# Pacing of the indirect DMAs on the GpSimd queue in the feed-forward projection (token scatter and early row gather)

A Trainium2 kernel in raw Bass, reviewed for correctness before it was run.

## The reference

~~~python
import numpy as np
import jax
import jax.numpy as jnp
def _softmax(x, axis=-1):
    return jax.nn.softmax(x, axis=axis)
def _gelu(x):
    return jax.nn.gelu(x, approximate=True)
def _silu(x):
    return jax.nn.silu(x)
def _sigmoid(x):
    return jax.nn.sigmoid(x)
def _layernorm(x, axis=-1, eps=1e-05):
    m = jnp.mean(x, axis=axis, keepdims=True)
    v = jnp.var(x, axis=axis, keepdims=True)
    return (x - m) / jnp.sqrt(v + eps)
def _scatter_add(tgt, idx, src, axis=0):
    return tgt.at[idx].add(src)
def _segment_sum(src, seg, n):
    return jax.ops.segment_sum(src, seg, n)
kernel_name = 'mk_macaron_d1_jaxref_r4_93890f'
def setup_inputs(seed: int=0):
    np.random.seed(seed)
    _w = jnp.asarray
    def _L0_attn_setup():
        import math
        import jax, jax.numpy as jnp
        import numpy as np
        D_HIDDEN = 256
        NB_HEADS = 16
        NUM_BUCKETS = 32
        MAX_DISTANCE = 128
        B, L = (2, 256)
        def _relative_position_bucket(relative_position, num_buckets=NUM_BUCKETS, max_distance=MAX_DISTANCE):
            n = -relative_position
            num_buckets = num_buckets // 2
            ret = (n < 0).astype(jnp.int32) * num_buckets
            n = jnp.abs(n)
            max_exact = num_buckets // 2
            is_small = n < max_exact
            val_if_large = max_exact + (jnp.log(jnp.maximum(n, 1).astype(jnp.float32) / max_exact) / math.log(max_distance / max_exact) * (num_buckets - max_exact)).astype(jnp.int32)
            val_if_large = jnp.minimum(val_if_large, num_buckets - 1)
            return ret + jnp.where(is_small, n, val_if_large)
        def layer_normalize(p):
            mean = jnp.mean(p, axis=-1, keepdims=True)
            st_dev = jnp.sqrt(jnp.mean((p - mean) ** 2, axis=-1, keepdims=True))
            return (p - mean) / st_dev
        def _encoder_block(x, Wq, bq, Wk, bk, Wv, bv, Wo, bo, rel_bias, W1, b1, W2, b2):
            d_batch, q_len, d = x.shape
            d_head = d // NB_HEADS
            q = x @ Wq.T + bq
            k = x @ Wk.T + bk
            v = x @ Wv.T + bv
            qm = q.reshape(d_batch * NB_HEADS, q_len, d_head)
            km = k.reshape(d_batch * NB_HEADS, q_len, d_head)
            vm = v.reshape(d_batch * NB_HEADS, q_len, d_head)
            att = jnp.einsum('nqd,nkd->nqk', qm, km)
            att = jax.nn.softmax(att, axis=-1)
            rel_pos = jnp.arange(q_len)[:, None] - jnp.arange(q_len)[None, :]
            buckets = _relative_position_bucket(rel_pos)
            single = rel_bias[buckets]
            batch_pos = jnp.transpose(jnp.tile(single, (1, 1, d_batch)), (2, 0, 1))
            att_out = jnp.einsum('nqk,nkd->nqd', att + batch_pos, vm)
            att_out = att_out.reshape(d_batch, q_len, d) @ Wo.T + bo
            att_block = layer_normalize(att_out + x)
            ff = (att_block @ W1.T + b1) @ W2.T + b2
            return layer_normalize(ff + att_block)
        key = jax.random.key(seed)
        ks = jax.random.split(key, 16)
        s = 1.0 / math.sqrt(D_HIDDEN)
        return {'x': jax.random.normal(ks[0], (B, L, D_HIDDEN), jnp.float32), 'Wq': jax.random.normal(ks[1], (D_HIDDEN, D_HIDDEN), jnp.float32) * s, 'bq': jax.random.normal(ks[2], (D_HIDDEN,), jnp.float32) * s, 'Wk': jax.random.normal(ks[3], (D_HIDDEN, D_HIDDEN), jnp.float32) * s, 'bk': jax.random.normal(ks[4], (D_HIDDEN,), jnp.float32) * s, 'Wv': jax.random.normal(ks[5], (D_HIDDEN, D_HIDDEN), jnp.float32) * s, 'bv': jax.random.normal(ks[6], (D_HIDDEN,), jnp.float32) * s, 'Wo': jax.random.normal(ks[7], (D_HIDDEN, D_HIDDEN), jnp.float32) * s, 'bo': jax.random.normal(ks[8], (D_HIDDEN,), jnp.float32) * s, 'rel_bias': jax.random.normal(ks[9], (NUM_BUCKETS, NB_HEADS), jnp.float32) * 0.02, 'W1': jax.random.normal(ks[10], (D_HIDDEN, D_HIDDEN), jnp.float32) * s, 'b1': jax.random.normal(ks[11], (D_HIDDEN,), jnp.float32) * s, 'W2': jax.random.normal(ks[12], (D_HIDDEN, D_HIDDEN), jnp.float32) * s, 'b2': jax.random.normal(ks[13], (D_HIDDEN,), jnp.float32) * s}
    _L0_attn_in = _L0_attn_setup()
    def _L0_ffn_setup():
        import jax, jax.numpy as jnp
        import numpy as np
        LATENT = 256
        LEAF_W = 64
        DEPTH = 4
        N_LEAVES = 2 ** DEPTH
        N_NODES = 2 ** DEPTH - 1
        B, S = (4, 512)
        def _fff_params(key, prefix):
            ks = jax.random.split(key, 4)
            d, h, l, n = (LATENT, LEAF_W, N_LEAVES, N_NODES)
            s_in = 1.0 / np.sqrt(d).astype(np.float32)
            s_h = 1.0 / np.sqrt(h).astype(np.float32)
            return {f'{prefix}_node_w': jax.random.normal(ks[0], (n, d), jnp.float32) * s_in, f'{prefix}_node_b': jax.random.normal(ks[1], (n,), jnp.float32) * s_in, f'{prefix}_w1': jax.random.normal(ks[2], (l, d, h), jnp.float32) * s_in, f'{prefix}_b1': jnp.zeros((l, h), jnp.float32), f'{prefix}_w2': jax.random.normal(ks[3], (l, h, d), jnp.float32) * s_h, f'{prefix}_b2': jnp.zeros((l, d), jnp.float32)}
        def _fff(x, node_w, node_b, w1, b1, w2, b2):
            Bx, Sx, D = x.shape
            xf = x.reshape(-1, D)
            N = xf.shape[0]
            cur = jnp.zeros((N,), jnp.int32)
            for _ in range(DEPTH):
                pw = node_w[cur]
                score = jnp.einsum('nd,nd->n', xf, pw) + node_b[cur]
                cur = 2 * cur + 1 + (score >= 0).astype(jnp.int32)
            leaf = cur - N_NODES
            sel = jax.nn.one_hot(leaf, N_LEAVES, dtype=xf.dtype)
            hidden_all = jax.nn.relu(jnp.einsum('nd,ldh->lnh', xf, w1) + b1[:, None, :])
            hidden = hidden_all * sel.T[:, :, None]
            out = jnp.einsum('lnh,lho->no', hidden, w2) + sel @ b2
            return out.reshape(Bx, Sx, D)
        key = jax.random.key(seed)
        kx, kq, kk, kv = jax.random.split(key, 4)
        inp = {'x': jax.random.normal(kx, (B, S, LATENT), jnp.float32)}
        inp.update(_fff_params(kq, 'q'))
        inp.update(_fff_params(kk, 'k'))
        inp.update(_fff_params(kv, 'v'))
        return inp
    _L0_ffn_in = _L0_ffn_setup()
    _d = {'L0_attn_x': _L0_attn_in['x'], 'L0_attn_Wq': _L0_attn_in['Wq'], 'L0_attn_bq': _L0_attn_in['bq'], 'L0_attn_Wk': _L0_attn_in['Wk'], 'L0_attn_bk': _L0_attn_in['bk'], 'L0_attn_Wv': _L0_attn_in['Wv'], 'L0_attn_bv': _L0_attn_in['bv'], 'L0_attn_Wo': _L0_attn_in['Wo'], 'L0_attn_bo': _L0_attn_in['bo'], 'L0_attn_rel_bias': _L0_attn_in['rel_bias'], 'L0_attn_W1': _L0_attn_in['W1'], 'L0_attn_b1': _L0_attn_in['b1'], 'L0_attn_W2': _L0_attn_in['W2'], 'L0_attn_b2': _L0_attn_in['b2'], 'L0_ffn_q_node_w': _L0_ffn_in['q_node_w'], 'L0_ffn_q_node_b': _L0_ffn_in['q_node_b'], 'L0_ffn_q_w1': _L0_ffn_in['q_w1'], 'L0_ffn_q_b1': _L0_ffn_in['q_b1'], 'L0_ffn_q_w2': _L0_ffn_in['q_w2'], 'L0_ffn_q_b2': _L0_ffn_in['q_b2'], 'L0_ffn_k_node_w': _L0_ffn_in['k_node_w'], 'L0_ffn_k_node_b': _L0_ffn_in['k_node_b'], 'L0_ffn_k_w1': _L0_ffn_in['k_w1'], 'L0_ffn_k_b1': _L0_ffn_in['k_b1'], 'L0_ffn_k_w2': _L0_ffn_in['k_w2'], 'L0_ffn_k_b2': _L0_ffn_in['k_b2'], 'L0_ffn_v_node_w': _L0_ffn_in['v_node_w'], 'L0_ffn_v_node_b': _L0_ffn_in['v_node_b'], 'L0_ffn_v_w1': _L0_ffn_in['v_w1'], 'L0_ffn_v_b1': _L0_ffn_in['v_b1'], 'L0_ffn_v_w2': _L0_ffn_in['v_w2'], 'L0_ffn_v_b2': _L0_ffn_in['v_b2']}
    _x0 = _d['L0_attn_x']
    _d['L0_attn_x'] = jax.random.normal(jax.random.fold_in(jax.random.key(seed), 1), (2, 2048, 256), dtype=_x0.dtype)
    del _x0
    return _d
def reference(L0_attn_x, L0_attn_Wq, L0_attn_bq, L0_attn_Wk, L0_attn_bk, L0_attn_Wv, L0_attn_bv, L0_attn_Wo, L0_attn_bo, L0_attn_rel_bias, L0_attn_W1, L0_attn_b1, L0_attn_W2, L0_attn_b2, L0_ffn_q_node_w, L0_ffn_q_node_b, L0_ffn_q_w1, L0_ffn_q_b1, L0_ffn_q_w2, L0_ffn_q_b2, L0_ffn_k_node_w, L0_ffn_k_node_b, L0_ffn_k_w1, L0_ffn_k_b1, L0_ffn_k_w2, L0_ffn_k_b2, L0_ffn_v_node_w, L0_ffn_v_node_b, L0_ffn_v_w1, L0_ffn_v_b1, L0_ffn_v_w2, L0_ffn_v_b2):
    def _L0_attn_ref(x, Wq, bq, Wk, bk, Wv, bv, Wo, bo, rel_bias, W1, b1, W2, b2):
        import math
        import jax, jax.numpy as jnp
        import numpy as np
        D_HIDDEN = 256
        NB_HEADS = 16
        NUM_BUCKETS = 32
        MAX_DISTANCE = 128
        B, L = (2, 256)
        def _relative_position_bucket(relative_position, num_buckets=NUM_BUCKETS, max_distance=MAX_DISTANCE):
            n = -relative_position
            num_buckets = num_buckets // 2
            ret = (n < 0).astype(jnp.int32) * num_buckets
            n = jnp.abs(n)
            max_exact = num_buckets // 2
            is_small = n < max_exact
            val_if_large = max_exact + (jnp.log(jnp.maximum(n, 1).astype(jnp.float32) / max_exact) / math.log(max_distance / max_exact) * (num_buckets - max_exact)).astype(jnp.int32)
            val_if_large = jnp.minimum(val_if_large, num_buckets - 1)
            return ret + jnp.where(is_small, n, val_if_large)
        def layer_normalize(p):
            mean = jnp.mean(p, axis=-1, keepdims=True)
            st_dev = jnp.sqrt(jnp.mean((p - mean) ** 2, axis=-1, keepdims=True))
            return (p - mean) / st_dev
        def _encoder_block(x, Wq, bq, Wk, bk, Wv, bv, Wo, bo, rel_bias, W1, b1, W2, b2):
            d_batch, q_len, d = x.shape
            d_head = d // NB_HEADS
            q = x @ Wq.T + bq
            k = x @ Wk.T + bk
            v = x @ Wv.T + bv
            qm = q.reshape(d_batch * NB_HEADS, q_len, d_head)
            km = k.reshape(d_batch * NB_HEADS, q_len, d_head)
            vm = v.reshape(d_batch * NB_HEADS, q_len, d_head)
            att = jnp.einsum('nqd,nkd->nqk', qm, km)
            att = jax.nn.softmax(att, axis=-1)
            rel_pos = jnp.arange(q_len)[:, None] - jnp.arange(q_len)[None, :]
            buckets = _relative_position_bucket(rel_pos)
            single = rel_bias[buckets]
            batch_pos = jnp.transpose(jnp.tile(single, (1, 1, d_batch)), (2, 0, 1))
            att_out = jnp.einsum('nqk,nkd->nqd', att + batch_pos, vm)
            att_out = att_out.reshape(d_batch, q_len, d) @ Wo.T + bo
            att_block = layer_normalize(att_out + x)
            ff = (att_block @ W1.T + b1) @ W2.T + b2
            return layer_normalize(ff + att_block)
        return _encoder_block(x, Wq, bq, Wk, bk, Wv, bv, Wo, bo, rel_bias, W1, b1, W2, b2)
    def _L0_ffn_ref(x, q_node_w, q_node_b, q_w1, q_b1, q_w2, q_b2, k_node_w, k_node_b, k_w1, k_b1, k_w2, k_b2, v_node_w, v_node_b, v_w1, v_b1, v_w2, v_b2):
        import jax, jax.numpy as jnp
        import numpy as np
        LATENT = 256
        LEAF_W = 64
        DEPTH = 4
        N_LEAVES = 2 ** DEPTH
        N_NODES = 2 ** DEPTH - 1
        B, S = (4, 512)
        def _fff_params(key, prefix):
            ks = jax.random.split(key, 4)
            d, h, l, n = (LATENT, LEAF_W, N_LEAVES, N_NODES)
            s_in = 1.0 / np.sqrt(d).astype(np.float32)
            s_h = 1.0 / np.sqrt(h).astype(np.float32)
            return {f'{prefix}_node_w': jax.random.normal(ks[0], (n, d), jnp.float32) * s_in, f'{prefix}_node_b': jax.random.normal(ks[1], (n,), jnp.float32) * s_in, f'{prefix}_w1': jax.random.normal(ks[2], (l, d, h), jnp.float32) * s_in, f'{prefix}_b1': jnp.zeros((l, h), jnp.float32), f'{prefix}_w2': jax.random.normal(ks[3], (l, h, d), jnp.float32) * s_h, f'{prefix}_b2': jnp.zeros((l, d), jnp.float32)}
        def _fff(x, node_w, node_b, w1, b1, w2, b2):
            Bx, Sx, D = x.shape
            xf = x.reshape(-1, D)
            N = xf.shape[0]
            cur = jnp.zeros((N,), jnp.int32)
            for _ in range(DEPTH):
                pw = node_w[cur]
                score = jnp.einsum('nd,nd->n', xf, pw) + node_b[cur]
                cur = 2 * cur + 1 + (score >= 0).astype(jnp.int32)
            leaf = cur - N_NODES
            sel = jax.nn.one_hot(leaf, N_LEAVES, dtype=xf.dtype)
            hidden_all = jax.nn.relu(jnp.einsum('nd,ldh->lnh', xf, w1) + b1[:, None, :])
            hidden = hidden_all * sel.T[:, :, None]
            out = jnp.einsum('lnh,lho->no', hidden, w2) + sel @ b2
            return out.reshape(Bx, Sx, D)
        q = _fff(x, q_node_w, q_node_b, q_w1, q_b1, q_w2, q_b2)
        k = _fff(x, k_node_w, k_node_b, k_w1, k_b1, k_w2, k_b2)
        v = _fff(x, v_node_w, v_node_b, v_w1, v_b1, v_w2, v_b2)
        scale = 1.0 / np.sqrt(LATENT).astype(np.float32)
        attn = jax.nn.softmax(jnp.einsum('bqd,bkd->bqk', q, k) * scale, axis=-1)
        return jnp.einsum('bqk,bkd->bqd', attn, v)
    x = L0_attn_x
    x = x + 0.5 * _L0_ffn_ref(_layernorm(x, axis=-1), L0_ffn_q_node_w, L0_ffn_q_node_b, L0_ffn_q_w1, L0_ffn_q_b1, L0_ffn_q_w2, L0_ffn_q_b2, L0_ffn_k_node_w, L0_ffn_k_node_b, L0_ffn_k_w1, L0_ffn_k_b1, L0_ffn_k_w2, L0_ffn_k_b2, L0_ffn_v_node_w, L0_ffn_v_node_b, L0_ffn_v_w1, L0_ffn_v_b1, L0_ffn_v_w2, L0_ffn_v_b2)
    x = x + _L0_attn_ref(_layernorm(x, axis=-1), L0_attn_Wq, L0_attn_bq, L0_attn_Wk, L0_attn_bk, L0_attn_Wv, L0_attn_bv, L0_attn_Wo, L0_attn_bo, L0_attn_rel_bias, L0_attn_W1, L0_attn_b1, L0_attn_W2, L0_attn_b2)
    x = x + 0.5 * _L0_ffn_ref(_layernorm(x, axis=-1), L0_ffn_q_node_w, L0_ffn_q_node_b, L0_ffn_q_w1, L0_ffn_q_b1, L0_ffn_q_w2, L0_ffn_q_b2, L0_ffn_k_node_w, L0_ffn_k_node_b, L0_ffn_k_w1, L0_ffn_k_b1, L0_ffn_k_w2, L0_ffn_k_b2, L0_ffn_v_node_w, L0_ffn_v_node_b, L0_ffn_v_w1, L0_ffn_v_b1, L0_ffn_v_w2, L0_ffn_v_b2)
    return x
_drawn_inputs = setup_inputs
def setup_inputs(seed=0):
    import zlib
    import numpy as np
    out = dict(_drawn_inputs(seed))
    spreads = {'L0_ffn_q_b1': (0.0, 0.8),
     'L0_ffn_q_b2': (0.0, 0.8),
     'L0_ffn_k_b1': (0.0, 0.8),
     'L0_ffn_k_b2': (0.0, 0.8),
     'L0_ffn_v_b1': (0.0, 0.439),
     'L0_ffn_v_b2': (0.0, 0.294)}
    factors = {'L0_ffn_q_node_w': 8.0,
     'L0_ffn_q_node_b': 8.0,
     'L0_ffn_q_w1': 8.0,
     'L0_ffn_q_w2': 8.0,
     'L0_ffn_k_node_w': 8.0,
     'L0_ffn_k_node_b': 8.0,
     'L0_ffn_k_w1': 8.0,
     'L0_ffn_k_w2': 8.0,
     'L0_ffn_v_node_b': 3.33}
    for name, (base, spread) in spreads.items():
        noise = np.random.default_rng([zlib.crc32(name.encode()), seed]).standard_normal(out[name].shape)
        drawn = base * np.exp(spread * noise) if base else spread * noise
        out[name] = jnp.asarray(drawn.astype(out[name].dtype))
    for name, factor in factors.items():
        out[name] = (out[name] * factor).astype(out[name].dtype)
    return out
~~~

## The kernel before

This version passed the check below.

Parts that the change does not touch are left out, as marked.

~~~python
from contextlib import ExitStack
import numpy as np
import concourse.bass as bass
from concourse import mybir
F32 = mybir.dt.float32
BF16 = mybir.dt.bfloat16
F32R = mybir.dt.float32r
I32 = mybir.dt.int32
ALU = mybir.AluOpType
ACT = mybir.ActivationFunctionType
AX_X = mybir.AxisListType.X
P = 128
B, S, D = 2, 2048, 256
N = B * S
C = D // P
TOK = 512
TILES = N // TOK
SUB = TOK // P
FF = 3
DEPTH, LEAF_W = 4, 64
LEAVES, NODES = 2 ** DEPTH, 2 ** DEPTH - 1
HID = LEAVES * LEAF_W
HC = HID // P
QT = S // P
SCALE = D ** -0.5
HEADS, DH = 16, 16
BLOCKS = B * HEADS
RC = D // DH
ROWS = P * RC
TERMS = 3
QKROWS = TERMS * DH
PARTS = 2
BUCKETS, TABLE = 32, 512
BIAS = 3
PASSES = [(0, 0), (1, 0), (0, 1)]
ORDER = (1, 2, 0)
GROUP = 4
SEG = N // P + LEAVES - 1
SEGS = -(-SEG // GROUP) * GROUP
EPS = 1e-5
Q_PART = [0, 1, 0]
K_PART = [0, 0, 1]
def norm_stats(nc, dve, x, stats, mv, pad, t, ln_moments):
    for s in range(SUB):
        last = nc.vector.bn_stats(stats[:, s, :], x[:, s, :])
    last.then_inc(ln_moments, 1)
    dve.wait_ge(ln_moments, 2 * t + 1)
    nc.vector.memset(pad[:, :], 0.0)
    for s in range(SUB):
        last = nc.vector.bn_aggr(mv[:, s, :], stats[:, s, :])
    last.then_inc(ln_moments, 1)
def norm_apply(nc, dve, x, xn, mv, std, t, ln_std, ln_rstd, xn_ready):
    dve.wait_ge(ln_std, t + 1)
    nc.vector.reciprocal(std[:, :], std[:, :]).then_inc(ln_rstd, 1)
    dve.wait_ge(ln_rstd, t + 1)
    for s in range(SUB):
        last = nc.vector.tensor_scalar(xn[:, s, :], x[:, s, :], mv[:, s, 0:1], std[:, s:s + 1],
                                       ALU.subtract, ALU.mult)
    last.then_inc(xn_ready, 1)
def transpose_tile(nc, rows, out, ident):
    for c in range(C):
        for s in range(SUB):
            last = nc.tensor.transpose(out[:, c, s * P:(s + 1) * P], rows[:, s, c * P:(c + 1) * P], ident[:, :])
    return last
def rows_of(dram, t):
    return dram[bass.ds(t * TOK, TOK), :].rearrange("(s p) d -> p s d", p=P)
def fff_project(nc, tag, sem, x_in, w, slots, k1T, v0, xs_d, ys_d, fill):
    GT = N // P
    WB, XB, YB = 4, 3, 2
    W1C = LEAF_W + 1
    LW = C * W1C + D
    FL = FF * LEAVES
    NT = FF * SEG
    PAD = LEAVES // 2
    with ExitStack() as ctx:
        def sb(name, shape, dt=F32):
            return ctx.enter_context(nc.sbuf_tensor(f"{name}_{tag}", shape, dt))
        def ps(name, shape):
            return ctx.enter_context(nc.psum_tensor(f"{name}_{tag}", shape, F32))
        ident = sb("ident", [P, P])
        tri = sb("tri", [P, P], BF16)
        onesb = sb("onesb", [P, P], BF16)
        node_w = sb("node_w", [P, C, FF * NODES])
        node_b = sb("node_b", [FF * NODES, 1])
        path = sb("path", [P, FL], BF16)
        marks = sb("marks", [LEAVES, SEGS, LEAVES])
        leaf_no = sb("leaf_no", [LEAVES, 1])
        b1 = sb("b1", [LEAVES, FF, W1C])
        eps = sb("eps", [P, 1])
        xn = sb("xn", [P, GT, D])
        xT = sb("xT", [P, C, TOK])
        stats = sb("stats", [P, SUB, 6])
        mv = sb("mv", [P, 2, SUB, 2])
        std = sb("std", [P, 2, SUB])
        shift = sb("shift", [P, 2, SUB])
        rightT = sb("rightT", [P, 2, TOK], BF16)
        sel = sb("sel", [P, GT * FF, LEAVES], BF16)
        before = sb("before", [P, 2, SUB, FL], BF16)
        rank_of = sb("rank_of", [P, SUB * FF, LEAVES])
        rank = sb("rank", [P, GT * FF])
        whole = sb("whole", [P, 2, FL], I32)
        ends = sb("ends", [P, 2, FF, PAD + LEAVES])
        start_of = sb("start_of", [P, GT, LEAVES])
        start = sb("start", [P, GT])
        behind = sb("behind", [LEAVES, SEGS, LEAVES])
        owner = sb("owner", [LEAVES, SEGS])
        owned = sb("owned", [LEAVES, FF, SEGS])
        leaf_at = sb("leaf_at", [1, FF, SEGS], I32)
        bias1 = sb("bias1", [W1C, FF, SEGS])
        xs = sb("xs", [P, XB, GROUP, D])
        xsT = sb("xsT", [P, 2, C, P])
        wa = sb("wa", [P, WB, C * W1C])
        leaf_w = sb("leaf_w", [P, 2, LEAVES * LW])
        h = sb("h", [W1C, 2, P])
        y = sb("y", [P, YB, GROUP, D])
        xT_ps = ps("xT_ps", [P, C, TOK])
        route_ps = ps("route_ps", [P, 512])
        rank_ps = ps("rank_ps", [P, 512])
        h_ps = ps("h_ps", [P, 2, 512])
        y_ps = ps("y_ps", [P, 2, 512])
        x_loaded = [sem(f"x_loaded{k}") for k in range(4)]
        constants_in, constants_set, blank = sem("constants_in"), sem("constants_set"), sem("blank")
        ln_moments, ln_std, ln_rstd, xn_ready = (
            sem(n) for n in ("ln_moments", "ln_std", "ln_rstd", "xn_ready"))
        xT_made, xT_copied = sem("xT_made"), sem("xT_copied")
        routed, right_set, paths_made = sem("routed"), sem("right_set"), sem("paths_made")
        chosen, before_step = sem("chosen"), sem("before_step")
        ranked, rank_step, counted = sem("ranked"), sem("rank_step"), sem("counted")
        start_step, slot_step, owner_step = sem("start_step"), sem("slot_step"), sem("owner_step")
        filled = [sem(f"filled{f}") for f in range(FF)]
        early_rows = ctx.enter_context(nc.semaphore(f"early_rows_{tag}"))
        scattered = [ctx.enter_context(nc.semaphore(f"scattered{f}_{tag}")) for f in range(FF)]
        rows_loaded = [sem(f"rows_loaded{k}") for k in range(XB)]
        leaf_w_in = [sem(f"leaf_w_in{k}") for k in range(FF)]
        bias_made, bias_copied = sem("bias_made"), sem("bias_copied")
        w1_copied = sem("w1_copied")
        turned, turn_copied = sem("turned"), sem("turn_copied")
        h_made, h_ready = sem("h_made"), sem("h_ready")
        y_made, y_copied = sem("y_made"), sem("y_copied")
        y_stored = [sem(f"y_stored{k}") for k in range(YB)]
        loads = [(ident[:, :], w["ident"]), (node_w[:, :, :], w["node_w"]), (node_b[:, :], w["node_b"]),
                 (tri[:, :], w["tri"]), (path[:, :], w["path"]), (marks[:, :, :], w["marks"]),
                 (leaf_no[:, :], w["leaf_no"]), (b1[:, :, :], w["b1"])]
        ALL_IN = 16 * len(loads)
        PER_F = -(-SEG // GROUP)
        GROUPS = FF * PER_F
        def place(n):
            i, j = n // SEG, n % SEG
            return ORDER[i], j, i * PER_F + j // GROUP
        def tiles_of(g):
            i, k = g // PER_F, g % PER_F
            return i * SEG + k * GROUP, min(GROUP, SEG - k * GROUP)
        def rows_in(dram, g):
            first, count = tiles_of(g)
            at = first % SEG * P
            return dram[ORDER[g // PER_F]][at:at + count * P, :].rearrange("(s p) d -> p s d", p=P), count
        last_of = {sum(tiles_of(g)) - 1: g for g in range(GROUPS)}
        block = ctx.enter_context(nc.Block())
        @block.sync
        def _(sp):
            def load_x(t):
                sp.dma_start(xn[:, t * SUB:(t + 1) * SUB, :], rows_of(x_in, t)).then_inc(x_loaded[t % 4], 16)
            def load_rows(g):
                if g % PER_F == 0:
                    sp.wait_ge(scattered[ORDER[g // PER_F]], 16 * GT)
                if g >= XB:
                    sp.wait_ge(turned, sum(tiles_of(g - XB)))
                src, count = rows_in(xs_d, g)
                sp.dma_start(xs[:, g % XB, 0:count], src).then_inc(rows_loaded[g % XB], 16)
            def load_leaves(i):
                leaves = leaf_w[:, i % 2].rearrange("p (l k) -> p l k", k=LW)
                sp.dma_start(leaves[:, :, 0:C * W1C], w["wa"][ORDER[i]]).then_inc(leaf_w_in[i], 16)
                sp.dma_start(leaves[0:W1C, :, C * W1C:LW], w["wb"][ORDER[i]]).then_inc(leaf_w_in[i], 16)
            def store(g):
                dst, count = rows_in(ys_d, g)
                sp.wait_ge(y_copied, sum(tiles_of(g)))
                sp.dma_start(dst, y[:, g % YB, 0:count]).then_inc(y_stored[g % YB], 16)
            load_x(0)
            for dst, src in loads:
                sp.dma_start(dst, src).then_inc(constants_in, 16)
            for t in range(1, 4):
                load_x(t)
            for t in range(4, TILES):
                sp.wait_ge(ln_moments, 2 * (t - 4) + 1)
                load_x(t)
            if fill:
                sp.wait_ge(blank, 1)
                for f in ORDER:
                    for first in range(0, SEG, YB * GROUP):
                        count = min(YB * GROUP, SEG - first)
                        dst = xs_d[f][first * P:(first + count) * P, :].rearrange("(s p) d -> p s d", p=P)
                        sp.dma_start(dst, y[:, :, :, :].rearrange("p k s d -> p (k s) d")[:, 0:count]).then_inc(filled[f], 16)
            for i in range(2):
                load_leaves(i)
            for g in range(XB):
                load_rows(g)
            for g in range(GROUPS):
                if g + XB < GROUPS:
                    load_rows(g + XB)
                store(g)
                if g == PER_F - 1:
                    load_leaves(2)
            for k in range(YB):
                sp.wait_ge(y_stored[k], 16 * len(range(k, GROUPS, YB)))
        @block.gpsimd
        def _(pool):
            def accumulate(t):
                pool.wait_ge(chosen, t + 1)
                for k in range(SUB):
                    dst = before[:, t % 2, k + 1] if k + 1 < SUB else before[:, (t + 1) % 2, 0]
                    pool.wait_ge(before_step, SUB * t + k)
                    if k == 0 and t >= 2:
                        pool.wait_ge(ranked, t - 1)
                    if k + 1 == SUB and t >= 1:
                        pool.wait_ge(ranked, t)
                    group = sel[:, (t * SUB + k) * FF:(t * SUB + k + 1) * FF, :].rearrange("p f l -> p (f l)")
                    nc.gpsimd.tensor_tensor(dst, before[:, t % 2, k], group, ALU.add).then_inc(before_step, 1)
            if fill:
                nc.gpsimd.memset(y[:, :, :, :], 0.0).then_inc(blank, 1)
            pool.wait_ge(constants_set, 1)
            for t in range(TILES):
                accumulate(t)
            for k, f in enumerate(ORDER):
                if fill:
                    pool.wait_ge(filled[f], 16 * -(-SEG // (YB * GROUP)))
                pool.wait_ge(slot_step, 3 * (k + 1))
                for t in range(GT):
                    pool.indirect_dma_start(xs_d[f], bass.IndirectOffsetOnAxis(slots[:, f, t:t + 1], 0),
                                            xn[:, t, :], None).then_inc(scattered[f], 16)
            k_rows = k1T[:, :, :, :].rearrange("p h c t -> p (h c t)").bitcast(F32)
            for i, f in enumerate(ORDER[:2]):
                for k in range(YB):
                    pool.wait_ge(y_stored[k], 16 * len(range(k, (i + 1) * PER_F, YB)))
                for t in range(QT):
                    dst = k_rows[:, t * D:(t + 1) * D] if f == 1 else v0[:, t, 1, :].bitcast(F32)
                    pool.indirect_dma_start(dst, None, ys_d[f],
                                            bass.IndirectOffsetOnAxis(slots[:, f, t:t + 1], 0)).then_inc(early_rows, 16)
            pool.wait_ge(early_rows, 16 * 2 * QT)
        @block.vector
        def _(dve):
            def moments(t):
                dve.wait_ge(x_loaded[t % 4], 16 * (t // 4 + 1))
                for s in range(SUB):
                    last = nc.vector.bn_stats(stats[:, s, :], xn[:, t * SUB + s, :])
                last.then_inc(ln_moments, 1)
                dve.wait_ge(ln_moments, 2 * t + 1)
                if t >= 2:
                    dve.wait_ge(xn_ready, t - 1)
                for s in range(SUB):
                    last = nc.vector.bn_aggr(mv[:, t % 2, s, :], stats[:, s, :])
                last.then_inc(ln_moments, 1)
            def scales(t):
                dve.wait_ge(ln_std, t + 1)
                nc.vector.reciprocal(std[:, t % 2], std[:, t % 2]).then_inc(ln_rstd, 1)
                dve.wait_ge(ln_rstd, 2 * t + 1)
                nc.vector.scalar_tensor_tensor(shift[:, t % 2], mv[:, t % 2, :, 0], -1.0, std[:, t % 2],
                                               ALU.mult, ALU.mult).then_inc(ln_rstd, 1)
            def decide(t):
                dve.wait_ge(routed, t + 1)
                if t >= 2:
                    dve.wait_ge(paths_made, t - 1)
                nc.vector.tensor_scalar(rightT[0:FF * NODES, t % 2], route_ps[0:FF * NODES, :], node_b[:, :], 0.0,
                                        ALU.add, ALU.is_ge).then_inc(right_set, 1)
            def choose(t):
                dve.wait_ge(paths_made, t + 1)
                nc.vector.tensor_scalar(sel[:, t * SUB * FF:(t + 1) * SUB * FF, :].rearrange("p g l -> p (g l)"),
                                        y_ps[:, 0, 0:SUB * FL], 0.0, None, ALU.is_ge).then_inc(chosen, 1)
            def own_rank(t):
                dve.wait_ge(ranked, t + 1)
                dve.wait_ge(rank_step, 2 * t)
                nc.vector.tensor_tensor(rank_of[:, :, :], rank_ps[:, 0:SUB * FL].rearrange("p (g l) -> p g l", l=LEAVES),
                                        sel[:, t * SUB * FF:(t + 1) * SUB * FF, :], ALU.mult).then_inc(rank_step, 1)
                dve.wait_ge(rank_step, 2 * t + 1)
                nc.vector.tensor_reduce(rank[:, t * SUB * FF:(t + 1) * SUB * FF], rank_of[:, :, :], AX_X,
                                        ALU.add).then_inc(rank_step, 1)
            def leaf_starts():
                dve.wait_ge(counted, 1)
                nc.vector.tensor_scalar(whole[:, 0], h_ps[:, 0, 0:FL], float(P - 1), None, ALU.add).then_inc(start_step, 1)
                dve.wait_ge(start_step, 1)
                nc.vector.tensor_scalar(whole[:, 1], whole[:, 0], 7, 7, ALU.logical_shift_right,
                                        ALU.logical_shift_left).then_inc(start_step, 1)
                dve.wait_ge(start_step, 2)
                nc.vector.tensor_copy(ends[:, 0, :, PAD:PAD + LEAVES],
                                      whole[:, 1].rearrange("p (f l) -> p f l", f=FF)).then_inc(start_step, 1)
                for k in range(DEPTH):
                    dve.wait_ge(start_step, 3 + k)
                    src, dst, by = ends[:, k % 2], ends[:, (k + 1) % 2], 2 ** k
                    nc.vector.tensor_tensor(dst[:, :, PAD:PAD + LEAVES], src[:, :, PAD:PAD + LEAVES],
                                            src[:, :, PAD - by:PAD - by + LEAVES], ALU.add).then_inc(start_step, 1)
                dve.wait_ge(start_step, 3 + DEPTH)
            def place_tokens(k, f):
                rows = sel[:, :, :].rearrange("p (t f) l -> p t f l", f=FF)[:, :, f, :]
                first = ends[:, 0, f:f + 1, PAD - 1:PAD - 1 + LEAVES].broadcast_to([P, GT, LEAVES])
                nc.vector.tensor_tensor(start_of[:, :, :], rows, first, ALU.mult).then_inc(slot_step, 1)
                dve.wait_ge(slot_step, 3 * k + 1)
                nc.vector.tensor_reduce(start[:, :], start_of[:, :, :], AX_X, ALU.add).then_inc(slot_step, 1)
                dve.wait_ge(slot_step, 3 * k + 2)
                nc.vector.tensor_tensor(slots[:, f, :], start[:, :], rank[:, :].rearrange("p (t f) -> p t f", f=FF)[:, :, f],
                                        ALU.add).then_inc(slot_step, 1)
            def own_tiles(k, f):
                past = ends[0:LEAVES, 0, f:f + 1, PAD:PAD + LEAVES].broadcast_to([LEAVES, SEGS, LEAVES])
                if k >= 1:
                    dve.wait_ge(owner_step, 4 * k)
                nc.vector.tensor_tensor(behind[:, :, :], marks[:, :, :], past, ALU.is_ge).then_inc(owner_step, 1)
                dve.wait_ge(owner_step, 4 * k + 1)
                nc.vector.tensor_reduce(owner[:, :], behind[:, :, :], AX_X, ALU.add).then_inc(owner_step, 1)
                dve.wait_ge(owner_step, 4 * k + 2)
                nc.vector.tensor_scalar(owned[:, f, :], owner[:, :], float(LEAVES - 1), leaf_no[:, :],
                                        ALU.min, ALU.is_equal).then_inc(owner_step, 1)
                nc.vector.tensor_scalar(leaf_at[:, f, :], owner[0:1, :], float(LEAVES - 1), float(LW),
                                        ALU.min, ALU.mult).then_inc(owner_step, 1)
            nc.vector.memset(onesb[:, :], 1.0)
            nc.vector.memset(rightT[:, :, :], 1.0)
            nc.vector.memset(before[:, 0, 0], 0.0)
            nc.vector.memset(ends[:, :, :, :], 0.0)
            nc.vector.memset(eps[:, :], EPS).then_inc(constants_set, 1)
            dve.wait_ge(constants_set, 1)
            moments(0)
            scales(0)
            moments(1)
            dve.wait_ge(constants_in, ALL_IN)
            for i in range(1, TILES + 2):
                if i < TILES:
                    scales(i)
                if i + 1 < TILES:
                    moments(i + 1)
                if i - 1 < TILES:
                    decide(i - 1)
                if i >= 2:
                    own_rank(i - 2)
                if i - 1 < TILES:
                    choose(i - 1)
            dve.wait_ge(rank_step, 2 * TILES)
            leaf_starts()
            for k, f in enumerate(ORDER):
                place_tokens(k, f)
                own_tiles(k, f)
            def copy_w1(n, leaves):
                f, j, _ = place(n)
                if j == 0:
                    dve.wait_ge(owner_step, 4 * (n // SEG + 1))
                    dve.wait_ge(leaf_w_in[n // SEG], 32)
                if j % GROUP == 0:
                    dve.reg_load(leaves, leaf_at[0:1, f, j:j + GROUP])
                at = dve.snap(leaves[j % GROUP], min_val=0, max_val=(LEAVES - 1) * LW)
                if n >= WB:
                    dve.wait_ge(h_made, n - WB + 1)
                nc.vector.tensor_copy(wa[:, n % WB], leaf_w[:, n // SEG % 2, bass.ds(at, C * W1C)]).then_inc(w1_copied, 1)
            with ExitStack() as held:
                leaves = [held.enter_context(dve.register(f"own{k}_{tag}")) for k in range(GROUP)]
                for n in range(2):
                    copy_w1(n, leaves)
                for n in range(NT):
                    if n + 2 < NT:
                        copy_w1(n + 2, leaves)
                    _, j, g = place(n)
                    dve.wait_ge(y_made, n + 1)
                    if n == 0 and fill:
                        for f in range(FF):
                            dve.wait_ge(filled[f], 16 * -(-SEG // (YB * GROUP)))
                    if j % GROUP == 0 and g >= YB:
                        dve.wait_ge(y_stored[g % YB], 16 * (g // YB))
                    nc.vector.tensor_copy(y[:, g % YB, j % GROUP], y_ps[:, n % 2, 0:D]).then_inc(y_copied, 1)
        @block.scalar
        def _(act):
            def deviations(t):
                act.wait_ge(ln_moments, 2 * t + 2)
                nc.scalar.activation(std[:, t % 2], mv[:, t % 2, :, 1], ACT.Sqrt, bias=eps[:, :]).then_inc(ln_std, 1)
            def normalise(t):
                act.wait_ge(ln_rstd, 2 * t + 2)
                for s in range(SUB):
                    row = xn[:, t * SUB + s, :]
                    last = nc.scalar.activation(row, row, ACT.Identity, bias=shift[:, t % 2, s:s + 1],
                                                scale=std[:, t % 2, s:s + 1])
                last.then_inc(xn_ready, 1)
            def copy_xT(t):
                act.wait_ge(xT_made, t + 1)
                act.wait_ge(routed, t)
                nc.scalar.copy(xT[:, :, :], xT_ps[:, :, :]).then_inc(xT_copied, 1)
            def copy_turned(n):
                act.wait_ge(turned, n + 1)
                if n >= 2:
                    act.wait_ge(h_made, n - 1)
                nc.scalar.copy(xsT[:, n % 2], xT_ps[:, n % 2, 0:D]).then_inc(turn_copied, 1)
            def hidden(n):
                act.wait_ge(h_made, n + 1)
                if n >= 2:
                    act.wait_ge(y_made, n - 1)
                f, j, _ = place(n)
                nc.scalar.activation(h[:, n % 2], h_ps[0:W1C, n % 2, 0:P], ACT.Relu,
                                     bias=bias1[:, f, j:j + 1]).then_inc(h_ready, 1)
            act.wait_ge(constants_set, 1)
            for i in range(TILES + 1):
                if i < TILES:
                    deviations(i)
                    normalise(i)
                if i >= 1:
                    copy_xT(i - 1)
            act.wait_ge(bias_made, 1)
            nc.scalar.copy(bias1[:, :, :].rearrange("p f s -> p (f s)"), route_ps[0:W1C, 0:FF * SEGS]).then_inc(bias_copied, 1)
            copy_turned(0)
            copy_turned(1)
            act.wait_ge(bias_copied, 1)
            for n in range(NT):
                hidden(n)
                if n + 2 < NT:
                    copy_turned(n + 2)
        @block.tensor
        def _(pe):
            def transpose_x(t):
                pe.wait_ge(xn_ready, t + 1)
                pe.wait_ge(xT_copied, t)
                transpose_tile(nc, xn[:, t * SUB:(t + 1) * SUB], xT_ps, ident).then_inc(xT_made, 1)
            def scores(t):
                pe.wait_ge(xT_copied, t + 1)
                pe.wait_ge(right_set, t)
                for c in range(C):
                    last = nc.tensor.matmul(route_ps[0:FF * NODES, :], node_w[:, c, :], xT[:, c, :],
                                            start=(c == 0), stop=(c == C - 1))
                last.then_inc(routed, 1)
            def paths(t):
                pe.wait_ge(right_set, t + 1)
                pe.wait_ge(chosen, t)
                for s in range(SUB):
                    last = nc.tensor.matmul(y_ps[:, 0, s * FL:(s + 1) * FL], rightT[:, t % 2, s * P:(s + 1) * P],
                                            path[:, :], start=True, stop=True)
                last.then_inc(paths_made, 1)
            def ranks(t):
                pe.wait_ge(chosen, t + 1)
                pe.wait_ge(before_step, SUB * t + SUB - 1)
# ... lines 431 to 502 left out
def fff_attend(nc, tag, sem, x_in, w, slots, k1T, v0, ys_d, x_out):
    STEPS = B * QT
    O_STEPS = 3
    KG = S // 512
    RR = 4
    EARLY = QT // 2
    FQ, FK, FV = 0, 1, 2
    with ExitStack() as ctx:
        def sb(name, shape, dt=F32):
            return ctx.enter_context(nc.sbuf_tensor(f"{name}_{tag}", shape, dt))
        def ps(name, shape):
            return ctx.enter_context(nc.psum_tensor(f"{name}_{tag}", shape, F32))
# ... lines 515 to 520 left out
        probsT = sb("probsT", [P, 2, KG, 512], F32R)
        v = [v0, sb("v1", [P, QT, 2, D], F32R)]
        nmax = sb("nmax", [P, 1])
        nbias = sb("nbias", [P, 1])
# ... lines 525 to 534 left out
        v_gathered = ctx.enter_context(nc.semaphore(f"v_gathered_{tag}"))
        gathered = [ctx.enter_context(nc.semaphore(f"gathered{k}_{tag}")) for k in range(RR)]
# ... lines 537 to 542 left out
        def k_of(i):
            return [QT + 2 * i, QT + 2 * i + 1] if i < EARLY else []
        def v_of(i):
            return [2 * i, 2 * i + 1] if EARLY <= i < QT else []
        def q_of(i):
            return [i + 2] if i + 2 < STEPS else []
# ... lines 549 to 553 left out
        nth = {g: n for n, g in enumerate(order)}
        turn_of = {g: n for n, g in enumerate([(FK, t) for t in range(QT)] + order)}
        kT = [k0T, k1T]
        k_rows = k1T[:, :, :, :].rearrange("p h c t -> p (h c t)").bitcast(F32)
        AHEAD = 1 + QT
# ... lines 559 to 575 left out
        def _(pool):
            for n, (f, t) in enumerate(order):
# ... lines 578 to 581 left out
                if n == RR - 1:
                    for later in range(QT, 2 * QT):
                        pool.indirect_dma_start(v[1][:, later - QT, 1, :].bitcast(F32), None, ys_d[FV],
                                                bass.IndirectOffsetOnAxis(slots[:, FV, later:later + 1], 0)).then_inc(v_gathered, 16)
        @block.tensor
        def _(pe):
            def turn(f, t):
                g = f, t
                n = turn_of[g]
                if n < QT:
                    row = k_rows[:, t * D:(t + 1) * D]
                else:
# ... lines 594 to 603 left out
            def scores(i, turns=()):
                b = i // QT
                pe.wait_ge(turn_split, turn_of[FQ, i] + 1)
                pe.wait_ge(turn_split, turn_of[FK, (b + 1) * QT - 1] + 1)
                pe.wait_ge(exp_done, i)
                for g in range(KG):
# ... lines 610 to 627 left out
            def attend(i):
                b = i // QT
                for g in range(KG):
                    pe.wait_ge(pT_split, KG * i + g + 1)
                    if g + 2 < KG:
                        group_T(i, g + 2)
                    if g == 0:
                        pe.wait_ge(out_ready, i)
                    if i % QT == 0:
                        pe.wait_ge(v_split, b * QT + 4 * g + 4)
                    for k in range(4):
                        first, final = g == 0 and k == 0, g == KG - 1 and k == 3
# ... lines 640 to 645 left out
            pe.wait_ge(ident_in, 16)
            for t in range(QT):
                turn(FK, t)
            turn(FQ, 0)
# ... lines 650 to 657 left out
        def _(dve):
# ... lines 659 to 668 left out
            def turn_low(f, t):
                n = turn_of[f, t]
                dve.wait_ge(turn_high, n + 1)
                parts = qT[:, t % 2] if f == FQ else kT[t // QT][:, :, :, t % QT * P:(t % QT + 1) * P]
                nc.vector.tensor_tensor(parts[:, 1], turn_bank(n).rearrange("p (c t) -> p c t", c=C),
                                        parts[:, 0].bitcast(F32), ALU.subtract).then_inc(turn_split, 1)
            def v_low(t):
                dve.wait_ge(v_high, t + 1)
                parts = v[t // QT][:, t % QT]
                nc.vector.tensor_tensor(parts[:, 1], parts[:, 1].bitcast(F32), parts[:, 0].bitcast(F32),
                                        ALU.subtract).then_inc(v_split, 1)
            def close(i):
# ... lines 681 to 690 left out
                nc.vector.scalar_tensor_tensor(out[:, :], o_ps[:, D:2 * D], weight[:, :], high[:, :],
                                               ALU.mult, ALU.add).then_inc(out_ready, 1)
            for t in range(QT):
                turn_low(FK, t)
            turn_low(FQ, 0)
            row_max(0)
            turn_low(FQ, 1)
            for i in range(STEPS):
                low_part(i, 0)
                low_part(i, 1)
                if i == 0:
                    for t in range(QT):
                        v_low(t)
                for g in turns_of(i):
# ... lines 705 to 713 left out
        def _(act):
            def turn_up(f, t):
                n = turn_of[f, t]
                act.wait_ge(row_turned, n + 1)
                if f == FQ and t >= 2:
                    act.wait_ge(s_made, t - 1)
                parts = qT[:, t % 2] if f == FQ else kT[t // QT][:, :, :, t % QT * P:(t % QT + 1) * P]
                nc.scalar.activation(parts[:, 0], turn_bank(n).rearrange("p (c t) -> p c t", c=C),
                                     ACT.Identity).then_inc(turn_high, 1)
            def v_up(t):
                if t >= QT:
                    act.wait_ge(v_gathered, 16 * QT)
                parts = v[t // QT][:, t % QT]
                nc.scalar.activation(parts[:, 0], parts[:, 1].bitcast(F32), ACT.Identity).then_inc(v_high, 1)
            def probabilities(i):
# ... lines 729 to 732 left out
            def high_part(i, g):
                act.wait_ge(pT_made, KG * i + g + 1)
                nc.scalar.activation(probsT[:, 0, g, :], pT_ps[:, g % 2, :], ACT.Identity).then_inc(pT_high, 1)
            for t in range(QT):
                turn_up(FK, t)
            turn_up(FQ, 0)
            probabilities(0)
            turn_up(FQ, 1)
            for i in range(STEPS):
                high_part(i, 0)
                high_part(i, 1)
                if i == 0:
                    for t in range(QT):
                        v_up(t)
                for g in turns_of(i):
# ... lines 748 to 758 left out
SPLIT = 2
def head_project(nc, tag, x_in, w, y_d, parts_d, v_d, table_d, skew_d, finished):
    with ExitStack() as ctx:
        def sb(name, shape, dt=F32):
            return ctx.enter_context(nc.sbuf_tensor(f"{name}_{tag}", shape, dt))
        def ps(name, shape):
            return ctx.enter_context(nc.psum_tensor(f"{name}_{tag}", shape, F32))
        def sem(name):
            return ctx.enter_context(nc.semaphore(f"{name}_{tag}"))
# ... lines 768 to 799 left out
        QK = 2 * C
        BANKS = QK + 2
        loads = [(ident[:, :], w["ident"]), (wqk[:, :, :, :], w["wqk"]), (bqk[:, :, :], w["bqk"]),
                 (wv[:, :, :], w["wv"]), (bv[:, :], w["bv"])]
        ALL_IN = 16 * len(loads)
# ... lines 805 to 943 left out
def head_attend(nc, tag, parts_d, v_d, skew_d, pos_d, att_d):
    with ExitStack() as ctx:
        def sb(name, shape, dt=F32):
            return ctx.enter_context(nc.sbuf_tensor(f"{name}_{tag}", shape, dt))
        def ps(name, shape, dt=F32):
            return ctx.enter_context(nc.psum_tensor(f"{name}_{tag}", shape, dt))
        def sem(name):
            return ctx.enter_context(nc.semaphore(f"{name}_{tag}"))
        SLOTS = 3
        COLS = 32
        LOW = P // 2
        KR = QKROWS + PARTS
        QG = ROWS // 512
        UNIT = RC * QG
        SCANS = RC * QG
        LEAD, LATE = 6, 2
        BANKS, TURNS = 4, 3
        QUADS = P // COLS
        HALF = 512 // 2
        W = B * DH
        POS_AT = RC // 2
# ... lines 965 to 999 left out
        LOADS = 2 * TERMS
        HEAD_LOADS = 3 + B
        MLOADS = QUADS * PARTS
        MSTEPS = 3
        FSTEPS = 2
        SUMS = 2 * RC
# ... lines 1006 to 1239 left out
        def _(dve):
# ... lines 1241 to 1272 left out
            TURN_AT = (LEAD + LATE) * QG - 2
# ... lines 1274 to 1306 left out
def head_close(nc, tag, w, att_d, y_d, x_in, x_out):
    with ExitStack() as ctx:
        def sb(name, shape, dt=F32):
            return ctx.enter_context(nc.sbuf_tensor(f"{name}_{tag}", shape, dt))
        def ps(name, shape):
            return ctx.enter_context(nc.psum_tensor(f"{name}_{tag}", shape, F32))
        def sem(name):
            return ctx.enter_context(nc.semaphore(f"{name}_{tag}"))
        SLOTS, SKEW = 4, 2
        STEPS = TILES + SKEW
# ... lines 1317 to 1342 left out
        FIRST_IN, FF_IN = 16 * len(first_loads), 16 * len(ff_loads)
        BIAS_STEPS = 8
# ... lines 1345 to 1569 left out
def macaron_kernel(nc, x, w, out):
    def dram(name, shape, dt=F32):
        return nc.dram_tensor(name, shape, dt).ap()
# ... lines 1573 to 1577 left out
    with ExitStack() as ctx:
        slots = ctx.enter_context(nc.sbuf_tensor("slots", [P, FF, N // P], I32))
        shared = {}
        def sem(name):
            if name not in shared:
                shared[name] = ctx.enter_context(nc.semaphore(name))
            return shared[name]
        def feed_forward(which, x_in, x_out):
            with ExitStack() as both:
                k1T = both.enter_context(nc.sbuf_tensor(f"k1T_{which}", [P, 2, C, S], F32R))
                v0 = both.enter_context(nc.sbuf_tensor(f"v0_{which}", [P, QT, 2, D], F32R))
# ... lines 1589 to 1600 left out
def arrays_of(a):
# ... lines 1602 to 1632 left out
    w["marks"] = np.tile(P * np.arange(SEGS, dtype=np.float32)[None, :, None], (LEAVES, 1, LEAVES))
# ... lines 1634 to 1647 left out
def kernel(**inputs):
# ... lines 1649 to 1653 left out
    aps = {k: nc.dram_tensor(f"in_{k}", v.shape, mybir.dt.from_np(v.dtype), kind="ExternalInput").ap()
           for k, v in arrays.items()}
    out = nc.dram_tensor("out", [N, D], F32, kind="ExternalOutput").ap()
# ... lines 1657 to 1660 left out
~~~

## The change

The change bounds how many software-generated indirect DMAs the GpSimd queue holds at once. Before each scatter of normalised rows into `xs_d[f]`, and before each early gather from `ys_d[f]` into `k1T` or `v0`, the queue waits on the completion semaphore so that about two transfers stay outstanding. Descriptor space should then not fill up over 32 back-to-back scatters per projection and 32 early gathers. The data flow, the addresses and the final totals stay as they were.

~~~diff
--- before.py
+++ after.py
@@ -224,15 +224,19 @@
                 if fill:
                     pool.wait_ge(filled[f], 16 * -(-SEG // (YB * GROUP)))
                 pool.wait_ge(slot_step, 3 * (k + 1))
                 for t in range(GT):
+                    if t >= 2:
+                        pool.wait_ge(scattered[f], 16 * (t - 1))
                     pool.indirect_dma_start(xs_d[f], bass.IndirectOffsetOnAxis(slots[:, f, t:t + 1], 0),
                                             xn[:, t, :], None).then_inc(scattered[f], 16)
             k_rows = k1T[:, :, :, :].rearrange("p h c t -> p (h c t)").bitcast(F32)
             for i, f in enumerate(ORDER[:2]):
                 for k in range(YB):
                     pool.wait_ge(y_stored[k], 16 * len(range(k, (i + 1) * PER_F, YB)))
                 for t in range(QT):
+                    if i * QT + t >= 2:
+                        pool.wait_ge(early_rows, 16 * (i * QT + t - 1))
                     dst = k_rows[:, t * D:(t + 1) * D] if f == 1 else v0[:, t, 1, :].bitcast(F32)
                     pool.indirect_dma_start(dst, None, ys_d[f],
                                             bass.IndirectOffsetOnAxis(slots[:, f, t:t + 1], 0)).then_inc(early_rows, 16)
             pool.wait_ge(early_rows, 16 * 2 * QT)
~~~

## The check

The check is the build for the chip, then a run in the instruction-level simulator with its race detector on. The run must end, and the outputs must be finite and agree with the reference within bounds. The ways it can end:

A. it passes
B. a data race: two accesses to the same memory (SBUF, PSUM or DRAM) that nothing orders, a PSUM bank conflict among them
C. a semaphore race: a wait that different increments can meet, or an increment or clear that is not ordered with a wait and can change what the wait sees
D. deadlock or hang: instructions wait on each other for ever, whether the build finds the cycle, the simulator stops, or the run times out
E. NaN or inf turns up in an output or on the way
F. wrong values: finite, but they differ from the reference by more than the check allows
G. a read of memory that was never written or still holds another tile's data, or an access out of bounds
H. the build refuses the kernel: no space, an operand or instruction that the hardware rules do not allow, or a check of the builder such as low-precision accumulation
I. the chip stops the program with an error

## The review, before the run

The change adds two waits, both on the Pool queue, and touches no operand. What can break is semaphore accounting, progress, and whatever the new timing exposes.

**Counts, scatter loop.** `GT = N // P` is 32. At trip `t`, DMAs 0..t-1 have been issued, so `scattered[f]` can reach 16·t. The new wait asks for 16·(t-1), which is reachable. After trip 31 the total is 16·32 = 512, which is what SP awaits with `sp.wait_ge(scattered[ORDER[g // PER_F]], 16 * GT)`. That total is unchanged.

**Counts, early gathers.** `QT` is 16 and the index `i * QT + t` runs from 0 to 31. The wait is for 16·(index-1) with `index` DMAs issued. The closing wait is `16 * 2 * QT` = 512, also unchanged.

**Deadlock.** Each new wait depends only on DMAs that the same queue has already issued. SP's stores and DVE's `y_copied` do not wait for the early gathers. The next projection's scatters still follow the previous ones in Pool order. No cycle is added.

**Data hazards.**
- The `xs_d` readers wait for the full count, so every scatter has landed by then.
- The `y_stored` waits before the gathers are unchanged. Store g+YB cannot start before DVE has seen store g through `dve.wait_ge(y_stored[g % YB], 16 * (g // YB))`, so a late Pool does not blur them.
- `k1T` and `v0` are used after the complete `early_rows` wait.
- Slower issue removes no edge that existed before.

**Shapes, numerics, initial values.** All addresses, dtypes and slot indices are the same. `scattered` and `early_rows` are still obtained per `tag`, and the old total waits already needed them to start at zero.

**Least trusted place: the meaning of the intermediate waits.** Take `t = 2`. DMAs 0 and 1 are both in flight, and both carry `.then_inc(scattered[f], 16)`. Pool then waits for `scattered[f] >= 16`.

The intended reading is that DMA 0 has finished. Nothing orders DMA 0's increment before DMA 1's. DMA 1 alone can supply the 16, or on the chip both can supply parts of it.

At `t = 3` the threshold is 32 with three DMAs issued. The previous wait did not establish which of the first two had ended, so any two of the three can meet it. The same holds for every trip to `t = 31`, for all three `f`, and for `early_rows` from index 2.

The Trainium skill's "DMA: Bandwidth & Descriptors" says that two DMAs in flight on one semaphore can satisfy an earlier DMA's threshold with the later one's increments, and that sharing an issuing queue does not order completions. It asks for one semaphore per in-flight slot.

The rest of the kernel keeps that rule:
- `x_loaded[t % 4]` is issued again only after `ln_moments` shows that the previous load of that slot was consumed.
- `rows_loaded[g % XB]` and `y_stored[g % YB]` are rings with one transfer per semaphore.
- `fff_attend` has `gathered{k}` for `RR` slots on this same Pool queue.
- Where many DMAs share a semaphore (`constants_in`, `filled[f]`, and the old `scattered` and `early_rows`), the wait is for the sum of all issued, which only one set of increments can meet.

The new waits are the only partial-sum waits over concurrent DMAs in the code shown. They guard no data, so the values would still be right. A detector that checks whether a wait has a unique set of increments would nevertheless object, first at `t = 2` of the first scattered projection, `f = 1`.

It passes only if the detector treats Pool-queue completions as in order. No line in the kernel shows that it does. Two alternating semaphores, each waited to its own full count, would give the same depth without the ambiguity.

Chances: A 0.30, B 0.02, C 0.62, D 0.02, E 0.005, F 0.01, G 0.01, H 0.01, I 0.005.

Forecast: C.

## The result

The version failed with a semaphore race.

~~~text
SemaphoreRace: Pool (I-342) waits for semaphore $129 scattered1_p1 >= 16, which can be met by Pool (I-336) (incremented it to 16) and also by Pool (I-339) (incremented it to 32): on hardware the wait may pass after either.
~~~

## The repair

A later version passed the same check. Against the failing version:

~~~diff
--- before.py
+++ after.py
@@ -122,20 +122,19 @@
         constants_in, constants_set, blank = sem("constants_in"), sem("constants_set"), sem("blank")
         ln_moments, ln_std, ln_rstd, xn_ready = (
             sem(n) for n in ("ln_moments", "ln_std", "ln_rstd", "xn_ready"))
         xT_made, xT_copied = sem("xT_made"), sem("xT_copied")
         routed, right_set, paths_made = sem("routed"), sem("right_set"), sem("paths_made")
         chosen, before_step = sem("chosen"), sem("before_step")
         ranked, rank_step, counted = sem("ranked"), sem("rank_step"), sem("counted")
         start_step, slot_step, owner_step = sem("start_step"), sem("slot_step"), sem("owner_step")
         filled = [sem(f"filled{f}") for f in range(FF)]
-        early_rows = ctx.enter_context(nc.semaphore(f"early_rows_{tag}"))
-        scattered = [ctx.enter_context(nc.semaphore(f"scattered{f}_{tag}")) for f in range(FF)]
+        moved = [ctx.enter_context(nc.semaphore(f"moved{u}_{tag}")) for u in range(2)]
         rows_loaded = [sem(f"rows_loaded{k}") for k in range(XB)]
         leaf_w_in = [sem(f"leaf_w_in{k}") for k in range(FF)]
         bias_made, bias_copied = sem("bias_made"), sem("bias_copied")
         w1_copied = sem("w1_copied")
         turned, turn_copied = sem("turned"), sem("turn_copied")
         h_made, h_ready = sem("h_made"), sem("h_ready")
         y_made, y_copied = sem("y_made"), sem("y_copied")
         y_stored = [sem(f"y_stored{k}") for k in range(YB)]
         loads = [(ident[:, :], w["ident"]), (node_w[:, :, :], w["node_w"]), (node_b[:, :], w["node_b"]),
@@ -156,19 +155,20 @@
             return dram[ORDER[g // PER_F]][at:at + count * P, :].rearrange("(s p) d -> p s d", p=P), count
         last_of = {sum(tiles_of(g)) - 1: g for g in range(GROUPS)}
         block = ctx.enter_context(nc.Block())
         @block.sync
         def _(sp):
             def load_x(t):
                 sp.dma_start(xn[:, t * SUB:(t + 1) * SUB, :], rows_of(x_in, t)).then_inc(x_loaded[t % 4], 16)
             def load_rows(g):
                 if g % PER_F == 0:
-                    sp.wait_ge(scattered[ORDER[g // PER_F]], 16 * GT)
+                    for u in range(2):
+                        sp.wait_ge(moved[u], 16 * (g // PER_F + 1) * GT // 2)
                 if g >= XB:
                     sp.wait_ge(turned, sum(tiles_of(g - XB)))
                 src, count = rows_in(xs_d, g)
                 sp.dma_start(xs[:, g % XB, 0:count], src).then_inc(rows_loaded[g % XB], 16)
             def load_leaves(i):
                 leaves = leaf_w[:, i % 2].rearrange("p (l k) -> p l k", k=LW)
                 sp.dma_start(leaves[:, :, 0:C * W1C], w["wa"][ORDER[i]]).then_inc(leaf_w_in[i], 16)
                 sp.dma_start(leaves[0:W1C, :, C * W1C:LW], w["wb"][ORDER[i]]).then_inc(leaf_w_in[i], 16)
             def store(g):
@@ -219,33 +219,33 @@
                 nc.gpsimd.memset(y[:, :, :, :], 0.0).then_inc(blank, 1)
             pool.wait_ge(constants_set, 1)
             for t in range(TILES):
                 accumulate(t)
             for k, f in enumerate(ORDER):
                 if fill:
                     pool.wait_ge(filled[f], 16 * -(-SEG // (YB * GROUP)))
                 pool.wait_ge(slot_step, 3 * (k + 1))
                 for t in range(GT):
-                    if t >= 2:
-                        pool.wait_ge(scattered[f], 16 * (t - 1))
+                    if k * GT + t >= 2:
+                        pool.wait_ge(moved[t % 2], 16 * ((k * GT + t) // 2))
                     pool.indirect_dma_start(xs_d[f], bass.IndirectOffsetOnAxis(slots[:, f, t:t + 1], 0),
-                                            xn[:, t, :], None).then_inc(scattered[f], 16)
+                                            xn[:, t, :], None).then_inc(moved[t % 2], 16)
             k_rows = k1T[:, :, :, :].rearrange("p h c t -> p (h c t)").bitcast(F32)
             for i, f in enumerate(ORDER[:2]):
                 for k in range(YB):
                     pool.wait_ge(y_stored[k], 16 * len(range(k, (i + 1) * PER_F, YB)))
                 for t in range(QT):
-                    if i * QT + t >= 2:
-                        pool.wait_ge(early_rows, 16 * (i * QT + t - 1))
+                    pool.wait_ge(moved[t % 2], 16 * ((FF * GT + i * QT + t) // 2))
                     dst = k_rows[:, t * D:(t + 1) * D] if f == 1 else v0[:, t, 1, :].bitcast(F32)
                     pool.indirect_dma_start(dst, None, ys_d[f],
-                                            bass.IndirectOffsetOnAxis(slots[:, f, t:t + 1], 0)).then_inc(early_rows, 16)
-            pool.wait_ge(early_rows, 16 * 2 * QT)
+                                            bass.IndirectOffsetOnAxis(slots[:, f, t:t + 1], 0)).then_inc(moved[t % 2], 16)
+            for u in range(2):
+                pool.wait_ge(moved[u], 16 * (FF * GT + 2 * QT) // 2)
         @block.vector
         def _(dve):
             def moments(t):
                 dve.wait_ge(x_loaded[t % 4], 16 * (t // 4 + 1))
                 for s in range(SUB):
                     last = nc.vector.bn_stats(stats[:, s, :], xn[:, t * SUB + s, :])
                 last.then_inc(ln_moments, 1)
                 dve.wait_ge(ln_moments, 2 * t + 1)
                 if t >= 2:
~~~

## Why

**The fault.** The scatter loop gains this pair of lines:

`if t >= 2:`
`pool.wait_ge(scattered[f], 16 * (t - 1))`

Every scatter of one projection increments that same semaphore through `.then_inc(scattered[f], 16)`. The wait asks for less than the sum already issued, so more than one increment can meet it.

**The arithmetic.** The first trip that waits is `t = 2`, and its threshold is 16·(2−1) = 16. By then the queue has issued exactly two DMAs on this semaphore, those of `t = 0` and `t = 1`. Pool has not waited for either of them.

Whichever finishes first brings the semaphore to 16. The threshold 16 occurs on no other trip, so I-342 belongs to `t = 2`. I-336 and I-339, which brought the value to 16 and to 32, are the scatters of `t = 0` and `t = 1`. In the simulated run they happened to finish in issue order, but the detector objects that nothing makes them do so.

Later trips have the same shape: before DMA `t`, 16·t has been issued and only 16·(t−1) is asked for. The gather wait, `pool.wait_ge(early_rows, 16 * (i * QT + t - 1))`, has it too from index 2 on. The message names only the first scatter wait, and a version with just the gather wait was not run.

The older waits for `16 * GT` and `16 * 2 * QT` are not at fault. Each asks for 16·32 = 512, everything issued, so all 32 increments are needed. The version before the change had those and passed.

**The repair.** It replaces `scattered` and `early_rows` by two semaphores, `moved[0]` and `moved[1]`, used in turn by `moved[t % 2]`. Before DMA number n, counted over all scatters, Pool waits for 16·(n // 2) on its semaphore.

`GT` and `QT` are even, so the parity of `t` equals the parity of n. Exactly n // 2 DMAs have used that semaphore before. The wait is therefore for the whole sum, and each semaphore has at most one DMA in flight. The gathers continue the numbering from `FF * GT` = 96, with the same property.

This also makes SP's partial totals sound. `16 * (g // PER_F + 1) * GT // 2` gives 256, 512 and 768. Each can be reached only by the 16th, 32nd or 48th DMA on that semaphore, because the next is not issued until that one has completed. The final wait is 16·(96 + 32) // 2 = 1024, which is 64 DMAs of 16 on each semaphore.

This cures the fault and does not merely silence the check: DMA n now really waits for DMA n−2, so the depth of two holds.

The working parts are the alternating semaphore and the threshold equal to everything issued on it. The changes in `load_rows` and at the end of the Pool block follow from the renaming and the split. Sharing the pair across all three projections and the gathers is not needed by this arithmetic. A separate pair per `f`, and another for the gathers, should remove the ambiguity as well (not run), but more than two DMAs could then be outstanding where one pair gives way to the next.

**Not settled.** The evidence does not show whether the failing version would have given correct values. It also does not show whether the pacing is needed for descriptor space.

## On a chip

On the chip the wait could pass on a mixture of the two DMAs' increments: the Trainium skill's "DMA: Bandwidth & Descriptors" says the engines of a DMA finish independently and that a later transfer's early completions can fill an earlier one's count. By the code, the new waits guard no data and readers still wait for the full 512, so the harm would be a looser limit on outstanding transfers rather than stale rows. Whether that looser limit would ever exhaust descriptor space is not shown.

## The review in hindsight

The forecast was right, down to the trip and the projection: "first at `t = 2` of the first scattered projection, `f = 1`". The deciding step was "Nothing orders DMA 0's increment before DMA 1's", set against a threshold of 16 with 32 already issued.

Comparing the threshold with the issued sum was the useful test. It separated the new waits from `constants_in`, `filled[f]` and the old totals, which ask for the sum of all issued. The review also checked the rings such as `rows_loaded[g % XB]`, which reuse a semaphore only after the earlier transfer on it is known to be complete.

The remaining doubt, whether the detector takes Pool-queue completions to be in order, is answered by the message: it does not. The suggested cure, "Two alternating semaphores, each waited to its own full count", has the shape of the repair that passed. No step in the review is contradicted by the run.

## What to carry to other kernels

When a change adds pacing to a stream of DMAs, compare each wait's threshold with the sum already issued on that semaphore. If the threshold is smaller and the later DMAs were not held back until the ones that make up the threshold had completed, different increments can meet it, even when all of them come from one queue. To hold a depth of d, rotate d semaphores and wait for everything issued on a semaphore before using it again. Then recount every other wait on those semaphores, totals for readers and the final drain included.
